# A change to a kernel

A Trainium2 kernel in raw Bass. Each change is traced through the code before it is run; then its result is given, and at the end why.

## The inputs

From the reference program:

~~~python
kernel_name = 'mk_sandwich_d1_jaxref_r8_140a74'
~~~

The reference program's inputs, by name, type and shape:

~~~text
L0_attn_x: float32 [2, 1024, 128]
L0_attn_wq: float32 [128, 1024]
L0_attn_wk_down: float32 [128, 64]
L0_attn_wv_down: float32 [128, 64]
L0_attn_wk_up: float32 [32, 128]
L0_attn_wv_up: float32 [32, 128]
L0_attn_wo: float32 [1024, 128]
L0_ffn_gate_weight: float32 [32, 128]
L0_ffn_gate_bias: float32 [32]
L0_ffn_w_gate: float32 [32, 128, 64]
L0_ffn_w_up: float32 [32, 128, 64]
L0_ffn_w_down: float32 [32, 64, 128]
L0_ffn_shared_w_gate: float32 [128, 64]
L0_ffn_shared_w_up: float32 [128, 64]
L0_ffn_shared_w_down: float32 [64, 128]
L0_ffn_anchor_w_gate: float32 [16, 128, 32]
L0_ffn_anchor_w_up: float32 [16, 128, 32]
L0_ffn_anchor_w_down: float32 [16, 32, 128]
~~~

## The kernel

This version passes the check below. Parts that the changes do not touch are left out, as marked.

~~~python
from contextlib import ExitStack
import concourse.bass as bass
from concourse import mybir
ACT = mybir.ActivationFunctionType
ALU = mybir.AluOpType
AX = mybir.AxisListType
F32 = mybir.dt.float32
F32R = mybir.dt.float32r
BF16 = mybir.dt.bfloat16
U32 = mybir.dt.uint32
P = 128
B, T, D = 2, 1024, 128
HEADS, GROUPS, HD, LAT = 8, 2, 128, 32
REP = HEADS // GROUPS
CH = 512
TPC = CH // P
CPB = T // CH
NCH = B * CPB
# ... lines 19 to 21 left out
QROWS = 3 * LAT
# ... lines 23 to 30 left out
ET, LT = E * EI // P, L * LI // P
MT = ET + LT + 1
SHARED = MT - 1
EQ, LQ = EI // ET, LI // LT
NU = NCH * MT
# ... lines 36 to 40 left out
CHUNK = [CPB * b + c for b, c in CHUNKS]
BLOCKS = [(b, c, g) for b, c in CHUNKS for g in range(GROUPS)]
NB = len(BLOCKS)
# ... lines 44 to 50 stand in the diff
ROUTE = (("POOL", 90), ("DVE", 120), ("POOL", 25), ("DVE", 60), ("POOL", 65), ("DVE", 25), ("POOL", 145), ("DVE", 50), ("DVE", 90), ("DVE", 90),
         ("POOL", 230), ("DVE", 30), ("POOL", 25), ("DVE", 20), ("POOL", 40), ("ACT", 32), ("POOL", 40))
ROUTE_STEPS = len(ROUTE)
ROUTED = {k: n for n, k in enumerate(k for k in range(NU) if k % MT != SHARED)}
def kts(n):
    return TPC * (BLOCKS[n][1] + 1)
def first_col(n, kt):
    return P * max(0, kt - TPC * BLOCKS[n][1])
def pack(cols):
# ... lines 60 to 73 left out
def p2_steps(n):
    out = []
    for kt in range(kts(n)):
        at = first_col(n, kt)
        if on_diagonal(n, kt):
            out.append(("p2", n, kt, 0, REP, at, P))
            at += P
        if at < CH:
            w = CH // (CH - at)
            w = 4 if w == 4 else 2 if w == 2 else 1
            out += [("p2", n, kt, j, w, at, CH - at) for j in range(0, REP, w)]
    return out
def part_heads(n, part):
    return (SPLIT[n], REP) if part else (0, SPLIT[n])
def parts_of(ev):
    return {part for part in range(len(ADDERS)) if ev[3] < part_heads(ev[1], part)[1] and part_heads(ev[1], part)[0] < ev[3] + ev[4]}
# ... lines 90 to 93 left out
        for kt in range(kts(n)):
# ... lines 95 to 111 left out
class Order:
    def __init__(self):
        self.steps = {}
        self.bank = {}
        self.before = {}
    def step(self, engine, ev, cost, rank, *after, bank=0, until=None):
        assert ev not in self.steps, ev
        self.steps[ev] = (engine, cost, rank, [a for a in after if a], bank, until)
    def settle(self):
        steps = self.steps
        left = {ev: len(set(s[3])) for ev, s in steps.items()}
        next_of = {}
        for ev, s in steps.items():
            for a in set(s[3]):
                next_of.setdefault(a, []).append(ev)
        end, lists = {}, {"PE": [], "DVE": [], "ACT": [], "POOL": [], "SP": [], "landing": []}
# ... lines 128 to 130 left out
        for ev in steps:
# ... lines 132 to 143 left out
        while any(ready.values()):
# ... lines 145 to 160 left out
            engine, cost, _, _, width, _ = steps[ev]
# ... lines 162 to 177 left out
def plan():
    o = Order()
    step = o.step
# ... lines 181 to 183 left out
    def leaves(user, parts=range(len(ADDERS))):
        if user is None:
            return []
        n, kt = user
# ... lines 188 to 219 left out
        rank = 1.85 if g else 0.7
# ... lines 221 to 224 left out
        rank = 0.75 + 0.02 * j
# ... lines 226 to 230 left out
        rank = 2.2 if c == 1 else c + 1.5
# ... lines 232 to 245 left out
    for n in range(NB):
        b, c, g = BLOCKS[n]
        m = chunk_of(n)
        rank = n + 0.2 if n > 1 else SECOND
        if n:
# ... lines 251 to 254 left out
            step("SP", ("q_dma", n), 60, rank, ("q_lo", n), ("q_hi_dma", n))
        ks = [("k_dma", CPB * b + cc) if CPB * b + cc else ("k0_lo", g) for cc in range(c + 1)]
        vs = [("v_copy", CPB * b + cc) for cc in range(c + 1)]
        steps = p1_steps(n)
        for x, ev in enumerate(steps):
            rank = n + 0.9 * x / len(steps) + 0.9
            _, _, i, j, h, wide = ev
            cols = p1_cols(ev)
            peak = ("max", *ev[1:])
# ... lines 264 to 270 stand in the diff
        steps = p2_steps(n)
        for x, ev in enumerate(steps):
            _, _, kt, j, w, at, own = ev
            rank = n + 2 + x / len(steps)
            cols = CH - first_col(n, kt)
            masked = on_diagonal(n, kt) and at == first_col(n, kt)
            step("PE", ev, max(19, own * w * 23 // CH) + 25 * masked, rank, ("s_dma", n), b and ("unit_rows",), bank=1, until=("exp", *ev[1:]))
            step("ACT", ("exp", *ev[1:]), 22 + w * own * 80 // 1000, rank, ev, *leaves(WAS[n, kt]))
            if ev == [e for e in steps if e[2] == kt][-1]:
# ... lines 280 to 291 stand in the diff
        rank = GROUPS * m + 3.6
        prior = m >= 1
        step("PE", ("post_out", m), 190, rank, ("yl", GROUPS * m + 1), ("yl", GROUPS * m), bank=1, until=("post_nrm", m))
        step("DVE", ("post_mom", m), 126, rank, ("post_out", m))
        step("POOL", ("post_rstd", m), 170, rank, ("post_mom", m))
        step("ACT", ("post_nrm", m), 165, rank, ("post_rstd", m), prior and ("post_T", m - 1))
        step("POOL", ("post_add", m), 129, rank, ("post_nrm", m))
        rank, pace = ROUTE_RANK[m], ROUTE_PACE[m]
        step("DVE", ("post_mom2", m), 126, rank, ("post_add", m))
# ... lines 301 to 312 left out
        for part in range(2):
# ... lines 314 to 325 left out
        rank = 100 + k
# ... lines 327 to 341 left out
        rank = 100 + MT * m + MT + 1
# ... lines 343 to 349 left out
    rank = 100 + NU + 1
# ... lines 351 to 359 left out
BUF, WAS = buffers()
PLACED, PLAN = plan()
BANK, BEFORE = PLACED.bank, PLACED.before
def count(engine, *kinds):
    return {ev: k + 1 for k, ev in enumerate(e for e in PLAN[engine] if e[0] in kinds)}
MISC = count("PE", "xT", "k0", "q0", "kproj", "vproj", "proj", "am", "am2", "shift", "post_out", "post_T", "post_logits", "post_cwT", "cwb", "fin_T")
SCORES = count("PE", "p1", "p2")
PV = count("PE", "pv")
ONES = count("PE", "ones")
G = count("PE", "g")
U = count("PE", "u")
# ... lines 371 to 377 stand in the diff
LO = count("DVE", "xT_lo", "a3_lo", "a_lo", "k0_lo", "q0_lo", "k_lo", "q_lo", "post_T_lo")
MAX = count("DVE", "max")
MOM = count("DVE", "xn_mom", "post_mom", "post_mom2", "fin_mom")
H = count("DVE", "h")
H_LO = count("DVE", "lo")
RSTD = count("POOL", "xn_rstd", "post_rstd", "post_rstd2", "fin_rstd")
ADD = [{ev: k + 1 for k, ev in enumerate(e for e in PLAN[engine] if e[0] == "add" and e[3] == part)} for part, engine in enumerate(ADDERS)]
MUL = count("POOL", "mul")
# ... lines 386 to 392 left out
def build(nc, x, wq, small, wo, gate_bias, w_gate, w_up, w_down,
          shared_w_gate, shared_w_up, shared_w_down, anchor_w_gate, anchor_w_up, anchor_w_down, out):
    with ExitStack() as ctx:
        def sb(name, shape, dt=F32):
            return ctx.enter_context(nc.sbuf_tensor(name, shape, dt))
        def sem(name):
            return ctx.enter_context(nc.semaphore(name))
# ... lines 400 to 406 left out
        q_lo = sb("q_lo", [P, CH], F32R)
# ... lines 408 to 410 left out
        with nc.sbuf_tensor("k_hi", [GROUPS * LAT, CH], F32R) as k_hi, nc.sbuf_tensor("k_lo", [GROUPS * LAT, CH], F32R) as k_lo:
# ... lines 412 to 417 left out
        a_lo = sb("a_lo", [P, HEADS * LAT], F32R)
# ... lines 419 to 426 left out
        ones = sb("ones", [P, LAT])
        sel = sb("sel", [WROWS, 2, P], F32R)
        cwb = sb("cwb", [P, 2, 2, CH])
# ... lines 430 to 453 left out
        rank = sb("rank", [P, TPC, EG])
# ... lines 455 to 470 left out
        with nc.sbuf_tensor("probs", [P, KTBUF, REP, CH], F32) as probs, nc.sbuf_tensor("raw", [P, MT * P], F32) as raw:
            pass
        silu = sb("silu", [P, HRING, CH])
# ... lines 474 to 480 left out
        a3_hi, a3_lo = (part[:, 0, 0:REP * QROWS] for part in (h_hi, h_lo))
        wk3_hi, wk3_lo = (part[:, 1, 0:GROUPS * QROWS] for part in (h_hi, h_lo))
        w_raw = raw[:, 0:MT * P].rearrange("p (t c) -> p t c", c=P)
        ps = ctx.enter_context(nc.psum_tensor("ps", [P, BANKS, CH], F32))
        def bank(ev):
            return ps[:, BANK[ev], :]
        def tiles(ap):
# ... lines 488 to 493 stand in the diff
            for part in range(len(ADDERS)):
                engine.wait_ge(added[part], ADD[part]["add", NB - 1, kt, part])
        def tail_tiles(half):
            return tiles(bank(("tail_T", half))[:, 0:CH // 2])
        def normed_of(ev):
            return normed_x if ev[0] in ("xn_nrm", "fin_nrm") else normed_p
# ... lines 500 to 520 left out
        normed_ready = sem("normed_ready")
# ... lines 522 to 532 left out
        copied = sem("copied")
        hi_ready = sem("hi_ready")
        lo_ready = sem("lo_ready")
        scores_full = sem("scores_full")
        max_ready = sem("max_ready")
        nm2_ready = sem("nm2_ready")
        exp_ready = sem("exp_ready")
        pv_done = sem("pv_done")
        added = [sem(f"added{part}") for part in range(len(ADDERS))]
        ones_done = sem("ones_done")
        recip_ready = sem("recip_ready")
        ylat_ready = sem("ylat_ready")
# ... lines 545 to 548 left out
        silu_ready = sem("silu_ready")
# ... lines 550 to 552 left out
        h_lo_ready = sem("h_lo_ready")
# ... lines 554 to 559 left out
        tail_ready = sem("tail_ready")
        vec_link = sem("vec_link")
# ... lines 562 to 567 stand in the diff
            def load_inner(experts, anchors, *shared):
                sp.dma_start(w_raw[:, 0:ET, :], experts.rearrange("p (t c) -> p t c", c=P)).then_inc(gu_w_in, 16)
                sp.dma_start(w_raw[:, ET:ET + LT, :], anchors.rearrange("p (t c) -> p t c", c=P)).then_inc(gu_w_in, 16)
                for r, part in enumerate(shared):
                    sp.dma_start(w_raw[:, SHARED, SI * r:SI * r + SI], part).then_inc(gu_w_in, 16)
            for ev in PLAN["SP"]:
# ... lines 574 to 580 left out
                elif kind == "load":
                    a = ev[1]
                    if a == 0:
                        sp.wait_ge(misc_full, max(MISC["am",], MISC["am2",]))
# ... lines 585 to 598 left out
                elif kind == "k_dma":
                    c = ev[1]
                    sp.wait_ge(lo_ready, LO["k_lo", c])
                    sp.dma_start(kst[LAT:2 * LAT, :, cols_of(c)].bitcast(F32), k_lo[:].bitcast(F32)).then_inc(k_in[c], 16)
                elif kind == "q_hi_dma":
                    n = ev[1]
                    sp.wait_ge(hi_ready, HI["q_hi", n])
                    if n >= QRING:
                        sp.wait_ge(scores_full, SCORES[p2_steps(n - QRING)[-1]])
# ... lines 608 to 630 left out
        def _(pool):
# ... lines 632 to 640 left out
            for ev in PLAN["POOL"]:
# ... lines 642 to 689 left out
                elif kind == "add":
                    _, n, kt, part = ev
                    j, end = part_heads(n, part)
                    cols = slice(first_col(n, kt), CH)
                    into = probs[:, BUF[n, 0], j:end, cols]
                    pool.wait_ge(pv_done, PV["pv", n, 0])
                    pool.wait_ge(exp_ready, max(EXP["exp", *e[1:]] for e in p2_steps(n) if e[2] == kt and part in parts_of(e)))
# ... lines 697 to 779 left out
        def _(act):
            for ev in PLAN["ACT"]:
# ... lines 782 to 818 left out
                        src = tiles(bank(("post_out", ev[1])))
# ... lines 820 to 824 left out
                        src = tiles(bank(("fin_T", ev[1])))
# ... lines 826 to 839 left out
                elif kind == "k_hi":
                    c = ev[1]
                    act.wait_ge(misc_full, MISC["kproj", c])
                    if c >= 2:
                        act.wait_ge(k_in[c - 1], 16 * 3)
                    nc.scalar.activation(k_hi[:], bank(("kproj", c))[0:GROUPS * LAT], ACT.Copy).then_inc(hi_ready, 1)
                elif kind == "q_hi":
                    n = ev[1]
                    act.wait_ge(misc_full, MISC["proj", n])
                    if n >= 2:
                        act.wait_ge(q_in[(n - 1) % QRING], q_landed(n - 1))
                    nc.scalar.activation(q_hi[:], bank(("proj", n)), ACT.Copy).then_inc(hi_ready, 1)
                elif kind == "m_copy":
                    act.wait_ge(misc_full, MISC["am2",])
                    nc.scalar.activation(m_sb[:].rearrange("p g d -> p (g d)"), bank(("am2",))[:, 0:GROUPS * D], ACT.Copy).then_inc(copied, 1)
                elif kind == "v_copy":
                    c = ev[1]
                    act.wait_ge(misc_full, MISC["vproj", c])
                    nc.scalar.activation(v_sb[:, TPC * c:TPC * c + TPC, :].rearrange("p t l -> p (t l)"),
                                         bank(("vproj", c))[:, 0:TPC * GROUPS * LAT], ACT.Copy).then_inc(copied, 1)
                elif kind == "shift_copy":
                    n = ev[1]
                    act.wait_ge(misc_full, MISC["shift", n])
                    if n >= 2:
                        act.wait_ge(shift_in[(n - 2) % QRING], 16 * ((n - 2) // QRING + 1))
                    nc.scalar.activation(shift_rows[:, n % 2, :], bank(("shift", n))[0:SHIFTS * REP], ACT.Copy).then_inc(copied, 1)
                elif kind == "exp":
                    _, n, kt, j, w, at, cols = ev
                    full = ("p2", *ev[1:])
                    act.wait_ge(scores_full, SCORES[full])
                    if WAS[n, kt]:
                        on, okt = WAS[n, kt]
                        act.wait_ge(pv_done, PV["pv", on, okt])
                        if okt == 0:
                            act.wait_ge(ones_done, ONES["ones", on])
                        else:
                            for part in range(len(ADDERS)):
                                act.wait_ge(added[part], ADD[part]["add", on, okt, part])
                    nc.scalar.activation(probs[:, BUF[n, kt], j:j + w, at:at + cols], bank(full)[:, 0:w * cols].rearrange("p (w c) -> p w c", w=w), ACT.Exp).then_inc(exp_ready, 1)
                elif kind == "post_tanh":
                    m = ev[1]
                    act.wait_ge(misc_full, MISC["post_logits", m])
                    if m >= 1:
                        act.wait_ge(route_done, ROUTE_STEPS * (m - 1) + 1)
                    nc.scalar.activation(enx[:].rearrange("p t e -> p (t e)"), bank(("post_logits", m))[:, 0:TPC * E], ACT.Tanh, scale=0.5).then_inc(copied, 1)
# ... lines 885 to 890 stand in the diff
                    if m >= 1:
                        act.wait_ge(misc_full, max(MISC["cwb", part, m - 1] for part in range(2)))
                    nc.scalar.activation(cwT[:], bank(("post_cwT", m))[0:WROWS], ACT.Copy).then_inc(copied, 1)
                elif kind == "cwb_copy":
                    _, part, m = ev
                    act.wait_ge(misc_full, MISC["cwb", part, m])
                    if m >= 2:
                        act.wait_ge(scaled_ready, MUL["mul", MT * (m - 1) - 2])
                    nc.scalar.activation(cwb[:, m % 2, part, :], bank(("cwb", part, m)), ACT.Copy, scale=(1.0, ANCHOR_ALPHA)[part]).then_inc(copied, 1)
                elif kind == "silu":
# ... lines 901 to 905 left out
                    if k in ROUTED:
                        act.wait_ge(g_full, G["g", k])
                        nc.scalar.activation(silu[:, k % HRING, :], bank(("g", k)), ACT.Silu).then_inc(silu_ready, 1)
                    else:
                        act.wait_ge(u_full, U["u", k])
                        nc.scalar.activation(silu[0:SI, k % HRING, :], bank(("u", k))[SI:P], ACT.Silu).then_inc(silu_ready, 1)
                elif kind == "hi":
# ... lines 913 to 915 left out
                    if k >= HRING:
                        act.wait_ge(down_done, DOWN["down", k - HRING])
                    else:
                        rows_left(act, HRING + k)
                    nc.scalar.activation(h_hi[0:rows, k % HRING, :], bank(("u", k))[0:rows], ACT.Copy).then_inc(h_hi_ready, 1)
                elif kind == "fin_copy":
                    m = ev[1]
                    act.wait_ge(down_done, DOWN["down", MT * m + MT - 1])
                    if m >= 1:
                        act.wait_ge(misc_full, MISC["fin_T", m - 1])
                    nc.scalar.activation(oT, sums(m)[:], ACT.Copy).then_inc(copied, 1)
                elif kind == "tail_copy":
                    half = ev[1]
                    cols = slice(CH // 2 * half, CH // 2 * half + CH // 2)
                    act.wait_ge(down_done, len(DOWN))
                    act.wait_ge(misc_full, MISC["fin_T", NCH - 2])
                    nc.scalar.activation(oT[:, cols], sums(NCH - 1)[:, cols], ACT.Copy).then_inc(tail_copied, 1)
# ... lines 933 to 941 left out
        def _(dve):
# ... lines 943 to 963 left out
            for ev in PLAN["DVE"]:
# ... lines 965 to 991 left out
                    nc.vector.tensor_tensor(a_lo[:], bank(("am",))[:, 0:HEADS * LAT], a_hi[:].bitcast(F32), ALU.subtract).then_inc(lo_ready, 1)
                elif kind == "a3_lo":
                    dve.wait_ge(hi_ready, HI["a3_hi",])
                    nc.vector.tensor_tensor(a3_lo.rearrange("p (j r l) -> p j r l", l=LAT, r=3),
                                            bank(("am",))[:, 0:REP * LAT].rearrange("p (l j) -> p j l", j=REP).unsqueeze(2).to_broadcast([P, REP, 3, LAT]),
                                            a3_hi.bitcast(F32).rearrange("p (j r l) -> p j r l", l=LAT, r=3), ALU.subtract).then_inc(lo_ready, 1)
                elif kind == "k0_lo":
# ... lines 999 to 1001 left out
                    nc.vector.tensor_tensor(mid, bank(("k0", g))[LAT:2 * LAT], mid.bitcast(F32), ALU.subtract).then_inc(lo_ready, 1)
                elif kind == "q0_lo":
                    j = ev[1]
                    end = qst[2 * LAT:QROWS, 0, j, :]
                    dve.wait_ge(hi_ready, HI["q0_hi", j])
                    nc.vector.tensor_tensor(end, bank(("q0", j))[2 * LAT:QROWS], end.bitcast(F32), ALU.subtract).then_inc(lo_ready, 1)
                elif kind in ("xT_lo", "post_T_lo"):
                    c = ev[1] if kind == "xT_lo" else CHUNK[ev[1]]
                    dve.wait_ge(hi_ready, HI[kind[:-2] + "hi", ev[1]])
                    nc.vector.tensor_tensor(xT_lo[:, cols_of(c)], bank((kind[:-3], ev[1])), xT_hi[:, cols_of(c)].bitcast(F32), ALU.subtract).then_inc(lo_ready, 1)
                elif kind == "k_lo":
                    c = ev[1]
                    dve.wait_ge(hi_ready, HI["k_hi", c])
                    nc.vector.tensor_tensor(k_lo[:], bank(("kproj", c))[0:GROUPS * LAT], k_hi[:].bitcast(F32), ALU.subtract).then_inc(lo_ready, 1)
                elif kind == "q_lo":
                    n = ev[1]
                    dve.wait_ge(hi_ready, HI["q_hi", n])
                    nc.vector.tensor_tensor(q_lo[:], bank(("proj", n)), q_hi[:].bitcast(F32), ALU.subtract).then_inc(lo_ready, 1)
                elif kind == "max":
# ... lines 1021 to 1024 left out
                    nc.vector.tensor_reduce(nmax_h[:, n % 2, i, j:j + w, h], bank(full)[:, 0:w * keys].rearrange("p (w k) -> p w k", w=w),
                                            AX.X, ALU.max, negate=True).then_inc(max_ready, 1)
                elif kind == "nm_split":
                    n = ev[1]
                    dve.wait_ge(max_ready, max(MAX["max", *e[1:]] for e in p1_steps(n)))
# ... lines 1030 to 1034 left out
                    if n >= 1:
                        dve.wait_ge(misc_full, MISC["shift", n - 1])
                    link(nc.vector.tensor_reduce(nm2[:, :, 0, :], heard, AX.X, ALU.min))
                    nc.vector.tensor_tensor(nm2[:, :, 1, :], left, nm2[:, :, 0, :].bitcast(F32), ALU.subtract).then_inc(nm2_ready, 1)
                elif kind == "add":
# ... lines 1040 to 1051 stand in the diff
                    link(nc.vector.transpose(rb[:], bank(("ones", n))))
                    link(nc.vector.reciprocal(inverse[:], rb[:].rearrange("p (q l) -> p q l", l=LAT)[:, :, 0]))
                    nc.vector.transpose(rb[:].rearrange("p (q l) -> p q l", l=LAT), inverse[:].unsqueeze(2).to_broadcast([P, CH // LAT, LAT])).then_inc(recip_ready, 1)
                elif kind == "yl":
                    n = ev[1]
                    dve.wait_ge(recip_ready, n + 1)
                    dve.wait_ge(pv_done, PV["pv", n, kts(n) - 1])
                    if n >= GROUPS:
                        dve.wait_ge(misc_full, MISC["post_out", n // GROUPS - 1])
                    nc.vector.tensor_tensor(ylat[:, BLOCKS[n][2], :], bank(("pv", n, 0)), rb[:], ALU.mult).then_inc(ylat_ready, 1)
                elif kind == "post_mom":
                    dve.wait_ge(misc_full, MISC["post_out", ev[1]])
                    moments(ev, tiles(bank(("post_out", ev[1]))))
# ... lines 1065 to 1067 left out
                elif kind == "fin_mom":
                    dve.wait_ge(misc_full, MISC["fin_T", ev[1]])
                    moments(ev, tiles(bank(("fin_T", ev[1]))))
# ... lines 1071 to 1097 left out
                elif kind == "h":
# ... lines 1099 to 1103 left out
                    else:
                        dve.wait_ge(silu_ready, SILU["silu", k])
                    up = bank(("u", k))[0:rows]
                    nc.vector.tensor_tensor(up, silu[0:rows, k % HRING, :], up, ALU.mult).then_inc(h_ready, 1)
                elif kind == "lo":
# ... lines 1109 to 1113 left out
                    nc.vector.tensor_tensor(h_lo[0:rows, k % HRING, :], bank(("u", k))[0:rows], h_hi[0:rows, k % HRING, :].bitcast(F32), ALU.subtract).then_inc(h_lo_ready, 1)
                elif kind == "tail_mom":
# ... lines 1116 to 1126 left out
                    nc.vector.tensor_scalar(tail_var[:, own], tail_mv[:, own, 1], EPS, None, ALU.add).then_inc(tail_moments, 1)
                elif kind == "tail_add":
# ... lines 1129 to 1131 left out
                    for t in range(2):
                        at = 2 * half + t
                        row = x_sb[:, TPC * CHUNK[-1] + at, :]
                        last = nc.vector.scalar_tensor_tensor(row, normed_x[:, at, :], tail_rstd[:, at:at + 1], row, ALU.mult, ALU.add)
# ... lines 1136 to 1186 stand in the diff
                return nc.tensor.matmul(dst, lhs[1], rhs[0], start=False, stop=True)
            pe.wait_ge(identity, 1)
            pe.wait_ge(filled, 2)
            for ev in PLAN["PE"]:
                kind = ev[0]
                if kind == "warm":
                    for _ in range(WARM):
                        nc.tensor.matmul(bank(ev)[:, 0:P], ident[:], ident[:], start=True, stop=True)
                elif kind == "hold":
                    for _ in range(HOLD):
                        nc.tensor.matmul(bank(ev)[:, 0:P], ident[:], ident[:], start=True, stop=True)
                elif kind == "k0":
# ... lines 1199 to 1224 stand in the diff
                    last.then_inc(misc_full, 1)
                elif kind in ("xT", "post_T"):
                    nrm = ("xn_nrm" if kind == "xT" else "post_nrm2", ev[1])
# ... lines 1228 to 1234 stand in the diff
                elif kind == "kproj":
# ... lines 1236 to 1249 stand in the diff
                    last.then_inc(misc_full, 1)
                elif kind == "proj":
                    n = ev[1]
                    b, c, g = BLOCKS[n]
# ... lines 1254 to 1260 stand in the diff
                    b, c, g = BLOCKS[n]
                    if n:
                        pe.wait_ge(q_in[n % QRING], q_landed(n))
                    else:
                        pe.wait_ge(lo_ready, max(LO["q0_lo", jj] for jj in range(j, j + w)))
                    for kc in range(CPB * b, CPB * b + c + 1):
                        if kc:
                            pe.wait_ge(k_in[kc], 16 * 3)
# ... lines 1269 to 1275 stand in the diff
                    for r in range(w):
                        last = nc.tensor.matmul(s[:, r, :], qst[0:QROWS, n % QRING, j + r, P * i:P * i + P], kst[0:QROWS, g, at:at + keys],
                                                start=(r == 0), stop=(h < c))
                    if h == c:
                        last = nc.tensor.matmul(s[:, :, P * i:P * i + P], ident_bf[:], mask1[:].unsqueeze(1).to_broadcast([P, w, P]), start=False, stop=True)
                    last.then_inc(scores_full, 1)
# ... lines 1282 to 1288 stand in the diff
                elif kind == "p2":
                    _, n, kt, j, w, first, cols = ev
                    b, c, g = BLOCKS[n]
# ... lines 1292 to 1298 stand in the diff
                    if masked:
                        last = nc.tensor.matmul(s, ident_bf[:], mask2[:].unsqueeze(1).to_broadcast([P, w, P]), start=False, stop=True)
                    last.then_inc(scores_full, 1)
                elif kind == "pv":
                    _, n, kt = ev
                    b, c, g = BLOCKS[n]
# ... lines 1305 to 1311 stand in the diff
                                                start=(kt == 0), stop=(kt == kts(n) - 1))
                    last.then_inc(pv_done, 1)
                elif kind == "ones":
# ... lines 1315 to 1321 stand in the diff
                elif kind == "post_out":
# ... lines 1323 to 1329 stand in the diff
                    last.then_inc(misc_full, 1)
                elif kind == "post_logits":
# ... lines 1332 to 1338 stand in the diff
                    last.then_inc(misc_full, 1)
# ... lines 1340 to 1346 stand in the diff
                elif kind == "cwb":
# ... lines 1348 to 1354 stand in the diff
                    m, t = divmod(k, MT)
                    cols = cols_of(CHUNK[m])
                    if t == 0:
# ... lines 1358 to 1371 stand in the diff
                    m, t = divmod(k, MT)
# ... lines 1373 to 1379 stand in the diff
                    nc.tensor.matmul(sums(m)[:], wd_lo[0:rows, t, :], hi, start=False, stop=(t == MT - 1)).then_inc(down_done, 1)
# ... lines 1381 to 1394 stand in the diff
                    last.then_inc(tail_full, 1)
_NAMES = ["attn_x", "attn_wq", "small", "attn_wo", "ffn_gate_bias",
# ... lines 1397 to 1436 left out
~~~

## The check

Each version is built for the chip and then run in the instruction-level simulator with its race detector on. The run must end, and the outputs must be finite and agree with the reference within bounds. A version can fail by a data race, a semaphore race, a deadlock, NaN or inf, wrong values, a read of memory that it has not written, or a refusal by the build. The simulator fills memory that was never written with NaN and refuses most reads of bytes that still belong to an earlier tile.

## Change 1, to the kernel above

~~~diff
--- before.py
+++ after.py
@@ -44,7 +44,7 @@
 BANKS = 8
 KTBUF = 4
 ADDERS = ("POOL", "DVE")
-SPLIT = (2, 3, 3, 3, 3, 3, 2, 2)
+SPLIT = (3,) * NB
 QRING = 3
 HRING = 3
 WSPLITS = range(0, MT, 3)
@@ -264,7 +264,7 @@
             qs = [("q_dma", n)] if n else [("q0_lo", jj) for jj in range(j, j + wide)]
             step("PE", ev, wide * max(19, cols * 23 // CH) + 16 * (h == c), rank, *qs, *ks, ("consts",), bank=1, until=peak)
             step("DVE", peak, 15 + wide * cols * 104 // 1000, rank, ev, n >= 2 and ("nm_split", n - 2))
-        step("DVE", ("nm_split", n), 45, n + 1, *[("max", *ev[1:]) for ev in steps], n >= 1 and ("shift", n - 1))
+        step("DVE", ("nm_split", n), 110, n + 1, *[("max", *ev[1:]) for ev in steps], n >= 1 and ("shift", n - 1))
         step("PE", ("shift", n), 60, n + 1, ("nm_split", n), bank=1, until=("shift_copy", n))
         step("ACT", ("shift_copy", n), 60, n + 1, ("shift", n), n >= 2 and ("s_dma", n - 2))
         step("SP", ("s_dma", n), 60, n + 1, ("shift_copy", n))
@@ -280,12 +280,16 @@
                 exps = [("exp", *e[1:]) for e in steps if e[2] == kt]
                 step("PE", ("pv", n, kt), 10 + cols * 17 // 100, rank - 0.2, *exps, *vs, kt and ("pv", n, kt - 1),
                      bank=0 if kt else 1, until=("yl", n))
-                for part, engine in enumerate(ADDERS):
-                    if kt:
-                        j, end = part_heads(n, part)
-                        cost = 18 + (end - j) * cols * 215 // 1000 if engine == "POOL" else 15 + (end - j) * cols * 105 // 1000
-                        step(engine, ("add", n, kt, part), cost, rank - 0.1, ("pv", n, 0), *[e for e in exps if part in parts_of(e)], kt > 1 and ("add", n, kt - 1, part))
-        step("PE", ("ones", n), 10 + CH * 17 // 100, n + 2.9, *(("add", n, kts(n) - 1, part) for part in range(len(ADDERS))), bank=1, until=("recip", n))
+                if kt == 0 and SPLIT[n] < REP:
+                    step("ACT", ("seed", n), 22 + (REP - SPLIT[n]) * 41, rank - 0.1, *[e for e in exps if 1 in parts_of(e)], bank=REP - SPLIT[n], until=("add", n, kts(n) - 1, 1))
+                if kt:
+                    step("POOL", ("add", n, kt, 0), 18 + SPLIT[n] * cols * 215 // 1000, rank - 0.1, ("pv", n, 0),
+                         *[e for e in exps if 0 in parts_of(e)], kt > 1 and ("add", n, kt - 1, 0))
+                    step("DVE", ("add", n, kt, 1), 15 + (REP - SPLIT[n]) * cols * 105 // 1000, rank - 0.1, *[e for e in exps if 1 in parts_of(e)],
+                         ("add", n, kt - 1, 1) if kt > 1 else ("seed", n), kt == kts(n) - 1 and ("pv", n, 0))
+                if kt == kts(n) - 2:
+                    step("ACT", ("sum_copy", n), 22 + (REP - SPLIT[n]) * 31, rank - 0.1, ("add", n, kt, 1), ("pv", n, 0))
+        step("PE", ("ones", n), 10 + CH * 17 // 100, n + 2.9, *(("add", n, kts(n) - 1, part) for part in range(len(ADDERS))), ("sum_copy", n), bank=1, until=("recip", n))
         step("DVE", ("recip", n), 170, n + 2, ("ones", n))
         step("DVE", ("yl", n), 70, n + 2, ("recip", n), ("pv", n, kts(n) - 1), n >= GROUPS and ("post_out", n // GROUPS - 1))
     for m in range(NCH):
@@ -371,7 +375,7 @@
 DOWN = count("PE", "down")
 HI = count("ACT", "xT_hi", "a3_hi", "a_hi", "k0_hi", "q0_hi", "k_hi", "q_hi", "post_T_hi")
 NORMED = count("ACT", "xn_nrm", "post_nrm", "post_nrm2", "fin_nrm")
-COPIED = count("ACT", "m_copy", "v_copy", "shift_copy", "cwT_copy", "cwb_copy", "post_tanh", "fin_copy")
+COPIED = count("ACT", "seed", "sum_copy", "m_copy", "v_copy", "shift_copy", "cwT_copy", "cwb_copy", "post_tanh", "fin_copy")
 EXP = count("ACT", "exp")
 SILU = count("ACT", "silu")
 H_HI = count("ACT", "hi")
@@ -488,6 +492,8 @@
             return ap.rearrange("p (t d) -> p t d", d=D)
         def sums(m):
             return bank(("down", MT * m))
+        def late_sums(n):
+            return ps[:, BANK["seed", n]:BANK["seed", n] + REP - SPLIT[n], :]
         def rows_left(engine, row):
             kt = (1, 2, 3, 0)[row // REP]
             engine.wait_ge(pv_done, PV["pv", NB - 1, kt])
@@ -562,6 +568,53 @@
         pool_link = sem("pool_link")
         x_rows = x.rearrange("b t d -> (b t) d").rearrange("(n p) d -> p n d", p=P)
         out_rows = out.rearrange("b t d -> (b t) d").rearrange("(n p) d -> p n d", p=P)
+        def bank_turn(engine, ev):
+            for user in BEFORE[ev]:
+                kind = user[0]
+                if kind == "p1":
+                    engine.wait_ge(max_ready, MAX["max", *user[1:]])
+                elif kind == "p2":
+                    engine.wait_ge(exp_ready, EXP["exp", *user[1:]])
+                elif kind in ("xT", "post_T"):
+                    engine.wait_ge(lo_ready, LO[kind + "_lo", user[1]])
+                elif kind == "kproj":
+                    engine.wait_ge(lo_ready, LO["k_lo", user[1]])
+                elif kind == "proj":
+                    engine.wait_ge(lo_ready, LO["q_lo", user[1]])
+                elif kind == "am":
+                    engine.wait_ge(lo_ready, LO["a_lo",])
+                elif kind in ("k0", "q0"):
+                    engine.wait_ge(lo_ready, LO[kind + "_lo", user[1]])
+                elif kind == "am2":
+                    engine.wait_ge(copied, COPIED["m_copy",])
+                elif kind == "vproj":
+                    engine.wait_ge(copied, COPIED["v_copy", user[1]])
+                elif kind == "shift":
+                    engine.wait_ge(copied, COPIED["shift_copy", user[1]])
+                elif kind == "post_logits":
+                    engine.wait_ge(copied, COPIED["post_tanh", user[1]])
+                elif kind == "post_cwT":
+                    engine.wait_ge(copied, COPIED["cwT_copy", user[1]])
+                elif kind == "cwb":
+                    engine.wait_ge(copied, COPIED["cwb_copy", *user[1:]])
+                elif kind == "post_out":
+                    engine.wait_ge(normed_ready, NORMED["post_nrm", user[1]])
+                elif kind == "fin_T":
+                    engine.wait_ge(normed_ready, NORMED["fin_nrm", user[1]])
+                elif kind == "pv":
+                    engine.wait_ge(ylat_ready, user[1] + 1)
+                elif kind == "seed":
+                    engine.wait_ge(added[1], ADD[1]["add", user[1], kts(user[1]) - 1, 1])
+                elif kind == "ones":
+                    engine.wait_ge(recip_ready, user[1] + 1)
+                elif kind == "down" and user[1] < NU - MT:
+                    engine.wait_ge(copied, COPIED["fin_copy", user[1] // MT])
+                elif kind in ("warm", "hold"):
+                    continue
+                elif kind == "g":
+                    engine.wait_ge(silu_ready, SILU["silu", user[1]])
+                else:
+                    engine.wait_ge(h_lo_ready, H_LO["lo", user[1]])
         block = ctx.enter_context(nc.Block())
         @block.sync
         def _(sp):
@@ -885,6 +938,17 @@
                 elif kind == "route":
                     act.wait_ge(route_done, ROUTE_STEPS * ev[1] + ev[2])
                     nc.scalar.activation(weights[:, :, 0:E], cw[:], ACT.Copy).then_inc(route_done, 1)
+                elif kind == "seed":
+                    n = ev[1]
+                    act.wait_ge(exp_ready, max(EXP["exp", *e[1:]] for e in p2_steps(n) if e[2] == 0 and 1 in parts_of(e)))
+                    bank_turn(act, ev)
+                    nc.scalar.activation(late_sums(n), probs[:, BUF[n, 0], SPLIT[n]:, :], ACT.Copy).then_inc(copied, 1)
+                elif kind == "sum_copy":
+                    n = ev[1]
+                    cols = slice(0, first_col(n, kts(n) - 1))
+                    act.wait_ge(added[1], ADD[1]["add", n, kts(n) - 2, 1])
+                    act.wait_ge(pv_done, PV["pv", n, 0])
+                    nc.scalar.activation(probs[:, BUF[n, 0], SPLIT[n]:, cols], late_sums(n)[:, :, cols], ACT.Copy).then_inc(copied, 1)
                 elif kind == "cwT_copy":
                     m = ev[1]
                     act.wait_ge(misc_full, MISC["post_cwT", m])
@@ -1040,12 +1104,16 @@
                     _, n, kt, part = ev
                     j, end = part_heads(n, part)
                     cols = slice(first_col(n, kt), CH)
-                    into = probs[:, BUF[n, 0], j:end, cols]
-                    dve.wait_ge(pv_done, PV["pv", n, 0])
+                    last = kt == kts(n) - 1
                     dve.wait_ge(exp_ready, max(EXP["exp", *e[1:]] for e in p2_steps(n) if e[2] == kt and part in parts_of(e)))
                     if kt > 1:
                         dve.wait_ge(added[part], ADD[part]["add", n, kt - 1, part])
-                    nc.vector.tensor_tensor(into, into, probs[:, BUF[n, kt], j:end, cols], ALU.add).then_inc(added[part], 1)
+                    else:
+                        dve.wait_ge(copied, COPIED["seed", n])
+                    if last:
+                        dve.wait_ge(pv_done, PV["pv", n, 0])
+                    into = probs[:, BUF[n, 0], j:end, cols] if last else late_sums(n)[:, :, cols]
+                    nc.vector.tensor_tensor(into, late_sums(n)[:, :, cols], probs[:, BUF[n, kt], j:end, cols], ALU.add).then_inc(added[part], 1)
                 elif kind == "recip":
                     n = ev[1]
                     dve.wait_ge(ones_done, ONES["ones", n])
@@ -1136,51 +1204,6 @@
                     last.then_inc(tail_ready, 1)
         @block.tensor
         def _(pe):
-            def bank_turn(ev):
-                for user in BEFORE[ev]:
-                    kind = user[0]
-                    if kind == "p1":
-                        pe.wait_ge(max_ready, MAX["max", *user[1:]])
-                    elif kind == "p2":
-                        pe.wait_ge(exp_ready, EXP["exp", *user[1:]])
-                    elif kind in ("xT", "post_T"):
-                        pe.wait_ge(lo_ready, LO[kind + "_lo", user[1]])
-                    elif kind == "kproj":
-                        pe.wait_ge(lo_ready, LO["k_lo", user[1]])
-                    elif kind == "proj":
-                        pe.wait_ge(lo_ready, LO["q_lo", user[1]])
-                    elif kind == "am":
-                        pe.wait_ge(lo_ready, LO["a_lo",])
-                    elif kind in ("k0", "q0"):
-                        pe.wait_ge(lo_ready, LO[kind + "_lo", user[1]])
-                    elif kind == "am2":
-                        pe.wait_ge(copied, COPIED["m_copy",])
-                    elif kind == "vproj":
-                        pe.wait_ge(copied, COPIED["v_copy", user[1]])
-                    elif kind == "shift":
-                        pe.wait_ge(copied, COPIED["shift_copy", user[1]])
-                    elif kind == "post_logits":
-                        pe.wait_ge(copied, COPIED["post_tanh", user[1]])
-                    elif kind == "post_cwT":
-                        pe.wait_ge(copied, COPIED["cwT_copy", user[1]])
-                    elif kind == "cwb":
-                        pe.wait_ge(copied, COPIED["cwb_copy", *user[1:]])
-                    elif kind == "post_out":
-                        pe.wait_ge(normed_ready, NORMED["post_nrm", user[1]])
-                    elif kind == "fin_T":
-                        pe.wait_ge(normed_ready, NORMED["fin_nrm", user[1]])
-                    elif kind == "pv":
-                        pe.wait_ge(ylat_ready, user[1] + 1)
-                    elif kind == "ones":
-                        pe.wait_ge(recip_ready, user[1] + 1)
-                    elif kind == "down" and user[1] < NU - MT:
-                        pe.wait_ge(copied, COPIED["fin_copy", user[1] // MT])
-                    elif kind in ("warm", "hold"):
-                        continue
-                    elif kind == "g":
-                        pe.wait_ge(silu_ready, SILU["silu", user[1]])
-                    else:
-                        pe.wait_ge(h_lo_ready, H_LO["lo", user[1]])
             def three(dst, lhs, rhs):
                 nc.tensor.matmul(dst, lhs[0], rhs[0], start=True, stop=False)
                 nc.tensor.matmul(dst, lhs[0], rhs[1], start=False, stop=False)
@@ -1199,26 +1222,26 @@
                     g = ev[1]
                     pe.wait_ge(wk3_ready, 1)
                     pe.wait_ge(lo_ready, LO["xT_lo", 0])
-                    bank_turn(ev)
+                    bank_turn(pe, ev)
                     own = slice(QROWS * g, QROWS * g + QROWS)
                     three(bank(ev)[0:QROWS], (wk3_hi[:, own], wk3_lo[:, own]), (xT_hi[:, cols_of(0)], xT_lo[:, cols_of(0)])).then_inc(misc_full, 1)
                 elif kind == "q0":
                     j = ev[1]
                     pe.wait_ge(lo_ready, max(LO["a3_lo",], LO["xT_lo", 0]))
-                    bank_turn(ev)
+                    bank_turn(pe, ev)
                     own = slice(QROWS * j, QROWS * j + QROWS)
                     three(bank(ev)[0:QROWS], (a3_hi[:, own], a3_lo[:, own]), (xT_hi[:, cols_of(0)], xT_lo[:, cols_of(0)])).then_inc(misc_full, 1)
                 elif kind == "am":
                     pe.wait_ge(up_scaled, 1)
                     pe.wait_ge(wq_in, 16)
-                    bank_turn(ev)
+                    bank_turn(pe, ev)
                     for h in range(HEADS):
                         last = nc.tensor.matmul(bank(ev)[:, 0:HEADS * LAT].rearrange("p (g l j) -> p g j l", l=LAT, j=REP)[:, h // REP, h % REP, :], wqT[:, h, :], smallT[:, 0:LAT], start=True, stop=True)
                     last.then_inc(misc_full, 1)
                 elif kind == "am2":
                     pe.wait_ge(small_in, 16)
                     pe.wait_ge(wo_in, 16)
-                    bank_turn(ev)
+                    bank_turn(pe, ev)
                     for h in range(HEADS):
                         g, j = h // REP, h % REP
                         last = nc.tensor.matmul(bank(ev)[LAT * j:LAT * j + LAT, D * g:D * g + D], smallT[:, E:E + LAT], wo_sb[:, h, :], start=True, stop=True)
@@ -1228,7 +1251,7 @@
                     pe.wait_ge(normed_ready, NORMED[nrm])
                     if ev == ("xT", 0):
                         pe.wait_ge(normed0_ready, 1)
-                    bank_turn(ev)
+                    bank_turn(pe, ev)
                     for t in range(TPC):
                         last = nc.tensor.transpose(bank(ev)[:, P * t:P * t + P], normed_of(nrm)[:, t, :], ident[:])
                     last.then_inc(misc_full, 1)
@@ -1236,14 +1259,14 @@
                     c = ev[1]
                     pe.wait_ge(wkv_ready, 1)
                     pe.wait_ge(lo_ready, LO["xT_lo", c])
-                    bank_turn(ev)
+                    bank_turn(pe, ev)
                     three(bank(ev), (wkv_hi[:], wkv_lo[:]), (xT_hi[:, cols_of(c)], xT_lo[:, cols_of(c)])).then_inc(misc_full, 1)
                 elif kind == "vproj":
                     c = ev[1]
                     wv = slice(GROUPS * LAT, 2 * GROUPS * LAT)
                     pe.wait_ge(wkv_ready, 1)
                     pe.wait_ge(lo_ready, LO["xT_lo", c])
-                    bank_turn(ev)
+                    bank_turn(pe, ev)
                     for t in range(TPC):
                         cols = slice(CH * c + P * t, CH * c + P * t + P)
                         last = three(bank(ev)[:, GROUPS * LAT * t:GROUPS * LAT * (t + 1)], (xT_hi[:, cols], xT_lo[:, cols]), (wkv_hi[:, wv], wkv_lo[:, wv]))
@@ -1254,7 +1277,7 @@
                     m = CPB * b + c
                     heads = slice(REP * LAT * g, REP * LAT * (g + 1))
                     pe.wait_ge(lo_ready, max(LO["a_lo",], LO["xT_lo", m]))
-                    bank_turn(ev)
+                    bank_turn(pe, ev)
                     three(bank(ev), (a_hi[:, heads], a_lo[:, heads]), (xT_hi[:, cols_of(m)], xT_lo[:, cols_of(m)])).then_inc(misc_full, 1)
                 elif kind == "p1":
                     _, n, i, j, h, w = ev
@@ -1269,7 +1292,7 @@
                         else:
                             pe.wait_ge(lo_ready, LO["k0_lo", g])
                     pe.wait_ge(masks, 3)
-                    bank_turn(ev)
+                    bank_turn(pe, ev)
                     at = T * b + CH * h
                     keys = p1_cols(ev)
                     s = bank(ev)[:, 0:w * keys].rearrange("p (w k) -> p w k", w=w)
@@ -1282,7 +1305,7 @@
                 elif kind == "shift":
                     n = ev[1]
                     pe.wait_ge(nm2_ready, n + 1)
-                    bank_turn(ev)
+                    bank_turn(pe, ev)
                     for i in range(TPC):
                         last = nc.tensor.transpose(bank(ev)[0:SHIFTS * REP, P * i:P * i + P], nm2[:, i].rearrange("p a j -> p (a j)").bitcast(F32), ident[:])
                     last.then_inc(misc_full, 1)
@@ -1292,7 +1315,7 @@
                     masked = on_diagonal(n, kt) and first == first_col(n, kt)
                     pe.wait_ge(shift_in[n % QRING], 16 * (n // QRING + 1))
                     pe.wait_ge(unit_rows[b], 1)
-                    bank_turn(ev)
+                    bank_turn(pe, ev)
                     at = T * b + P * kt
                     s = bank(ev)[:, 0:w * cols].rearrange("p (w c) -> p w c", w=w)
                     last = nc.tensor.matmul(s, kst[0:KROWS, g, at:at + P], qst[0:KROWS, n % QRING, j:j + w, first:first + cols], start=True, stop=not masked)
@@ -1305,7 +1328,7 @@
                     cols = slice(first_col(n, kt), CH)
                     pe.wait_ge(exp_ready, max(EXP["exp", *e[1:]] for e in p2_steps(n) if e[2] == kt))
                     if kt == 0:
-                        bank_turn(ev)
+                        bank_turn(pe, ev)
                         pe.wait_ge(copied, max(COPIED["v_copy", CPB * b + cc] for cc in range(c + 1)))
                     for j in range(REP):
                         last = nc.tensor.matmul(bank(("pv", n, 0))[LAT * j:LAT * j + LAT, cols], v_sb[:, (T // P) * b + kt, LAT * g:LAT * g + LAT], probs[:, BUF[n, kt], j, cols],
@@ -1315,7 +1338,8 @@
                     n = ev[1]
                     for part in range(len(ADDERS)):
                         pe.wait_ge(added[part], ADD[part]["add", n, kts(n) - 1, part])
-                    bank_turn(ev)
+                    pe.wait_ge(copied, COPIED["sum_copy", n])
+                    bank_turn(pe, ev)
                     for j in range(REP):
                         last = nc.tensor.matmul(bank(ev)[LAT * j:LAT * j + LAT, :], ones[:], probs[:, BUF[n, 0], j, :], start=True, stop=True)
                     last.then_inc(ones_done, 1)
@@ -1323,7 +1347,7 @@
                     m = ev[1]
                     pe.wait_ge(ylat_ready, GROUPS * (m + 1))
                     pe.wait_ge(copied, COPIED["m_copy",])
-                    bank_turn(ev)
+                    bank_turn(pe, ev)
                     for t in range(TPC):
                         for g in range(GROUPS):
                             last = nc.tensor.matmul(bank(ev)[:, D * t:D * t + D], ylat[:, g, P * t:P * t + P], m_sb[:, g, :], start=(g == 0), stop=(g == GROUPS - 1))
@@ -1332,7 +1356,7 @@
                     m = ev[1]
                     pe.wait_ge(lo_ready, LO["post_T_lo", m])
                     pe.wait_ge(gw_ready, 1)
-                    bank_turn(ev)
+                    bank_turn(pe, ev)
                     for t in range(TPC):
                         cols = slice(CH * CHUNK[m] + P * t, CH * CHUNK[m] + P * t + P)
                         last = three(bank(ev)[:, E * t:E * t + E], (xT_hi[:, cols], xT_lo[:, cols]), (gwT_hi[:], gwT_lo[:]))
@@ -1340,7 +1364,7 @@
                 elif kind == "post_cwT":
                     m = ev[1]
                     pe.wait_ge(route_done, ROUTE_STEPS * (m + 1))
-                    bank_turn(ev)
+                    bank_turn(pe, ev)
                     for t in range(TPC):
                         last = nc.tensor.transpose(bank(ev)[0:WROWS, P * t:P * t + P], weights[:, t, :].bitcast(F32), ident[:])
                     last.then_inc(misc_full, 1)
@@ -1348,7 +1372,7 @@
                     _, part, m = ev
                     pe.wait_ge(copied, COPIED["cwT_copy", m])
                     pe.wait_ge(tables, 4)
-                    bank_turn(ev)
+                    bank_turn(pe, ev)
                     nc.tensor.matmul(bank(ev), sel[:, part, :], cwT[:], start=True, stop=True).then_inc(misc_full, 1)
                 elif kind == "g":
                     k = ev[1]
@@ -1358,14 +1382,14 @@
                         pe.wait_ge(lo_ready, LO["post_T_lo", m])
                     if k == 0:
                         pe.wait_ge(split_done, 3 * len(WSPLITS))
-                    bank_turn(ev)
+                    bank_turn(pe, ev)
                     three(bank(ev), (w_hi[:, 0, t, :], w_lo[:, 0, t, :]), (xT_hi[:, cols], xT_lo[:, cols])).then_inc(g_full, 1)
                 elif kind == "u":
                     k = ev[1]
                     m, t = divmod(k, MT)
                     cols = cols_of(CHUNK[m])
                     a = 1 if k in ROUTED else 0
-                    bank_turn(ev)
+                    bank_turn(pe, ev)
                     three(bank(ev), (w_hi[:, a, t, :], w_lo[:, a, t, :]), (xT_hi[:, cols], xT_lo[:, cols])).then_inc(u_full, 1)
                 elif kind == "down":
                     k = ev[1]
@@ -1373,7 +1397,7 @@
                     rows = P if k in ROUTED else SI
                     pe.wait_ge(h_lo_ready, H_LO["lo", k])
                     if t == 0:
-                        bank_turn(ev)
+                        bank_turn(pe, ev)
                     hi, lo = h_hi[0:rows, k % HRING, :], h_lo[0:rows, k % HRING, :]
                     nc.tensor.matmul(sums(m)[:], wd_hi[0:rows, t, :], hi, start=(t == 0), stop=False)
                     nc.tensor.matmul(sums(m)[:], wd_hi[0:rows, t, :], lo, start=False, stop=False)
@@ -1381,14 +1405,14 @@
                 elif kind == "fin_T":
                     m = ev[1]
                     pe.wait_ge(copied, COPIED["fin_copy", m])
-                    bank_turn(ev)
+                    bank_turn(pe, ev)
                     for t in range(TPC):
                         last = nc.tensor.transpose(bank(ev)[:, P * t:P * t + P], oT[:, P * t:P * t + P], ident[:])
                     last.then_inc(misc_full, 1)
                 elif kind == "tail_T":
                     half = ev[1]
                     pe.wait_ge(tail_copied, half + 1)
-                    bank_turn(ev)
+                    bank_turn(pe, ev)
                     for t in range(2):
                         at = P * (2 * half + t)
                         last = nc.tensor.transpose(tail_tiles(half)[:, t, :], oT[:, at:at + P], ident[:])
~~~

### Trace

1. The hunks in order:
 - `SPLIT` becomes `(3,) * NB`.
 - `nm_split` gets plan cost 110.
 - The plan gains ACT steps `seed` (one PSUM bank, held until the last part-1 add) and `sum_copy`. The POOL and DVE adds are written apart, and `ones` also depends on `sum_copy`.
 - `COPIED` counts the two new kinds.
 - `late_sums(n)` is a view of the seed's bank.
 - `bank_turn` moves out of the PE block, takes an engine, and gains a `seed` branch.
 - ACT gets code for `seed` and `sum_copy`.
 - The DVE add now accumulates in PSUM, and its last trip writes to `probs`.
 - PE calls become `bank_turn(pe, ev)`, and `ones` waits for `sum_copy`.

2. SPLIT. `part_heads(n, 0)` is (0, 3) and `part_heads(n, 1)` is (3, 4). POOL owns three heads and DVE one. The old tuple had eight entries, so NB = 8. `REP - SPLIT[n]` is 1, so `late_sums(n)` is [128, 1, 512] of F32, exactly one 2 KiB bank. The head ranges do not overlap. The `nm_split` cost affects only the plan: its order and its choice of banks.

3. Seed. Does it read complete data? With c = 0, kt = 0 lies on the diagonal. Its steps are (j 0, w 4, at 0, 128 columns), then four of w = 1 covering columns 128 to 511. The seed waits for `max(EXP[...])` over the steps that touch part 1, so head 3 is written over all 512 columns. `first_col(n, 0)` is 0 in the other blocks too. The bank is therefore written in full before the first add, and each part-1 add waits for the seed directly or through the chain.

4. Legality. ACT copies F32 from SBUF to PSUM. The DVE add takes one PSUM input and one SBUF input. The Trainium skill allows a VectorE instruction at most one tensor input from PSUM, and 4-byte writes there. Shapes agree: [128, 1, cols] on each side. POOL stays on `probs` and never names PSUM. No refusal follows from these operands.

5. Add loop for c = 0, where kts = 4.
 - kt = 1: columns 128 to 511 are accumulated in the bank, after `COPIED["seed", n]`.
 - kt = 2: columns 256 to 511, after add 1.
 - kt = 3: `last` is true, columns 384 to 511, from bank plus probs into `probs[BUF[n, 0]]`, after add 2 and `PV["pv", n, 0]`.

 `sum_copy` moves columns 0 to 383, after add 2 and the same pv. Together they fill 512 columns and the values are right. For c = 1, kts = 8: adds 1 to 6 stay in PSUM, `sum_copy` follows add 6, and add 7 again covers 384 to 511. The arithmetic holds.

6. `probs` as a target. pv at kt = 0 reads head 3 of that buffer, and both writers wait for `PV["pv", n, 0]`. The seed's read precedes them through the add chain. `ones` waits for both last adds and for `COPIED["sum_copy", n]`. An `exp` taking a former kt = 0 buffer waits for `ones_done`, hence for `sum_copy` as well. The SBUF side closes.

7. Semaphores. `copied` is raised in ACT plan order by the kinds in `COPIED`, now with the two new ones, each incrementing by 1. `added[1]` still receives one increment per part-1 add on DVE. The counts match the waits.

8. Seed taking over a bank. `bank_turn(act, ev)` waits for the earlier user's reader. For `warm` and `hold` it does `continue`, which relied on PE order. Could ACT write while such a matmul runs? The seed waits for exps of scores that PE issued, and matmuls complete in program order, so any filler issued before those scores is done. Where the plan places `hold` is in lines left out, so that part stays open.

9. Last add against `sum_copy`. Question: are these two accesses to one bank ordered? ACT issues `act.wait_ge(added[1], ADD[1]["add", n, kts(n) - 2, 1])` plus the pv wait, then reads `late_sums(n)[:, :, cols]`. DVE's last add waits for the exp of kts-1, for add kts-2 and for the pv, then reads the same bank at columns 384 to 511. Neither waits for the other. One implicit order is possible: if ACT's plan put `sum_copy` ahead of the final exp, the wait on that exp would cover it, since the ScalarE queue is strict FIFO.

10. Which way does the plan lean? The final diagonal step is a single exp, w = 4, cost 22 + 512 * 80 // 1000 = 62. It needs only its scores. `sum_copy` becomes ready only after add kts-2 on DVE, which itself follows the exps of kts-2; that add costs 15 + 256 * 105 // 1000 = 41. ACT would thus normally have the final exp available first. Afterwards `sum_copy` (cost 53) and the last add (cost 15 + 13 = 28) become ready together and overlap. By the Trainium skill's PSUM page, ScalarE and VectorE reading one bank and quadrant at once collide, even at disjoint columns. Whether the checker reports read against read is not shown.

11. Bank release. The plan frees the bank with `until=("add", n, kts(n) - 1, 1)`, and the run does `engine.wait_ge(added[1], ADD[1]["add", user[1], kts(user[1]) - 1, 1])`. The bank has a second reader, `sum_copy`, which no line of the `seed` branch awaits. With the order of step 10, the last add ends after about 28 units while `sum_copy` still needs about 25. A PE step such as p1, p2 or g that gets this bank may then write with `start=True` under ACT's read. Only `ones` waits for `sum_copy` by itself. That is an unordered write against a read of the same bytes, independent of the read-read question.

12. Can all eight blocks escape? Each would need, for instance, `sum_copy` ahead of its final exp in `PLAN["ACT"]`, or `ones` or a dependent of it as the next tenant. The body of `settle` and the resulting order are left out, so this cannot be excluded, but nothing printed forces it, and a free bank goes to whichever step is ready.

13. Deadlock. The plan lists every run-time dependency of the new steps: seed on exps and bank, adds on seed, `sum_copy` on add kts-2 and pv, `ones` on all. kts is at least 4, so add kts-2 exists. No cycle appears.

14. Weighing. Values, counts and operands hold. The fault is that the seed's bank has two final readers and only one guards its release, and those two also share the bank unordered. The forecast is a data race on PSUM, with some chance that the planned ACT order hides it.

Verdict before the run: it fails with a data race (chance of passing: 27 in 100).

### Result

The version failed with a data race.

~~~text
PsumBankConflict: PSUM bank conflict (core 0): Activation READ(ps) and the earlier DVE READ(ps) both use PSUM bank 4, partitions 0-31, and nothing orders them: the earlier instruction is DVE instruction #87 and engine Activation is only synchronized with DVE instructions through #86.
Prior Instruction I-2541 : DVE TensorTensor wait:S[pv_done]>=1 out=[dt.float32@probs_set+1920:[[8192, 128], [1, 128]]] in=[dt.float32@ps_set+2432:[[4096, 128], [1, 128]], dt.float32@probs_set+8064:[[8192, 128], [1, 128]]] op=AluOpType.add  update:S[added1]++1
Current Instruction I-947 : ACT Activation wait:S[pv_done]>=1 out=[dt.float32@probs_set+1536:[[8192, 128], [1, 384]]] in=[dt.float32@ps_set+2048:[[4096, 128], [1, 384]], 0, 1, 0] func=ActivationFunctionType.Copy  update:S[copied]++1
~~~

## Trying a fix

Step 9 found this. The message's DVE #87 is block 0's last add, reading columns 384 to 511 of bank 4. The Activation read is `sum_copy`, columns 0 to 383, synchronized only through #86. Making the last add wait for `sum_copy` also mends the release in step 11.

~~~diff
--- before.py
+++ after.py
@@ -287,5 +287,5 @@
                          *[e for e in exps if 0 in parts_of(e)], kt > 1 and ("add", n, kt - 1, 0))
                     step("DVE", ("add", n, kt, 1), 15 + (REP - SPLIT[n]) * cols * 105 // 1000, rank - 0.1, *[e for e in exps if 1 in parts_of(e)],
-                         ("add", n, kt - 1, 1) if kt > 1 else ("seed", n), kt == kts(n) - 1 and ("pv", n, 0))
+                         ("add", n, kt - 1, 1) if kt > 1 else ("seed", n), kt == kts(n) - 1 and ("pv", n, 0), kt == kts(n) - 1 and ("sum_copy", n))
                 if kt == kts(n) - 2:
                     step("ACT", ("sum_copy", n), 22 + (REP - SPLIT[n]) * 31, rank - 0.1, ("add", n, kt, 1), ("pv", n, 0))
@@ -1113,4 +1113,5 @@
                     if last:
                         dve.wait_ge(pv_done, PV["pv", n, 0])
+                        dve.wait_ge(copied, COPIED["sum_copy", n])
                     into = probs[:, BUF[n, 0], j:end, cols] if last else late_sums(n)[:, :, cols]
                     nc.vector.tensor_tensor(into, late_sums(n)[:, :, cols], probs[:, BUF[n, kt], j:end, cols], ALU.add).then_inc(added[part], 1)
~~~

The DVE read now follows the ACT read, and the existing bank release on the last add covers both readers. The plan carries the same edge, so its engine orders should admit the new wait without a deadlock. `sum_copy` needs only add kts-2 and pv, so no cycle arises. No count or space changes. The left-out placement of `hold` banks and the planned orders remain the risk, but passing is more likely than not. Chance of passing: 76 in 100.

The patched version passed the check.

The pass confirms that the ordering clears the reported conflict and deadlocks nothing; the patched version was not run on a chip. The patch cures the fault: the new wait orders the two reads, whose overlap on one bank and quadrant was the fault. The new edge may also have moved other planned steps, whose order is not printed. The last add's pv wait and the direct `sum_copy` wait of `ones` are now redundant but harmless. "block 0's last add" is likely, but rests on left-out plan order.

## Why change 1 failed

The deciding rule is in the Trainium skill's PSUM page: two engines on one bank and quadrant at once collide, reads against reads included, even at disjoint columns. Before the change the part-1 sum stayed in `probs`, in SBUF, so no PSUM bank had these two readers.

On a chip, overlapping reads would raise an error and mostly return wrong data. This was not run there.

The trace in hindsight. The forecast was right. Step 9 decided it, by finding that "Neither waits for the other". Step 12's escape with "`ones` or a dependent of it as the next tenant" holds only against step 11's release fault: it leaves the two reads unordered, and the run reports those. Step 10's "It needs only its scores" is too narrow: where `WAS[n, kt]` is set, the printed `exp` also waits for the pv of the buffer's former user and for its adds or `ones`.

The result settles step 10's doubt whether read against read is reported, and step 12's whether the plan hides the conflict. Step 10's timing was an estimate from plan costs, and steps 8 and 12 rested on left-out lines. Step 11's release fault, not reported by the run, is absent from the patched version: the last add, which frees the bank, now follows `sum_copy`.

To carry over. When a change moves an accumulator into PSUM, check that any two accesses by different engines to one bank and quadrant are ordered, reads against reads and disjoint columns included, and that the event which frees the bank follows its last access on every engine.
